# A change to a kernel

A Trainium2 kernel in Tile for eight cores. Each change is traced through the code before it is run; then its result is given, and at the end why.

## The inputs

From the reference program:

~~~python
kernel_name = 'mk_seq_preln_d1_jaxref_r4_0d9228'
~~~

The reference program's inputs, by name, type and shape, before any split over the cores:

~~~text
L0_attn_x: bfloat16 [2, 2048, 256]
L0_attn_Wq: bfloat16 [256, 256]
L0_attn_bq: bfloat16 [256]
L0_attn_Wk: bfloat16 [256, 256]
L0_attn_bk: bfloat16 [256]
L0_attn_Wv: bfloat16 [256, 256]
L0_attn_bv: bfloat16 [256]
L0_attn_Wo: bfloat16 [256, 256]
L0_attn_bo: bfloat16 [256]
L0_attn_nrope_freq: bfloat16 [1]
L0_ffn_gate_w: bfloat16 [8, 256]
L0_ffn_w_up: bfloat16 [8, 768, 256]
L0_ffn_w_down: bfloat16 [8, 256, 384]
L0_ffn_sg_gate: bfloat16 [384, 256]
L0_ffn_sg_up: bfloat16 [384, 256]
L0_ffn_sg_down: bfloat16 [256, 384]
~~~

## The kernel

This version passes the check below.

~~~python
import math
import numpy as np
from concourse import mybir
from concourse.libnrt import (
    PhysicalAddress,
    get_dma_mask_from_physical,
    logical_to_physical_core_id,
)
import concourse.bass as bass
BF = mybir.dt.bfloat16
F32 = mybir.dt.float32
U32 = mybir.dt.uint32
AF = mybir.ActivationFunctionType
ALU = mybir.AluOpType
ET = mybir.EngineType
AX = mybir.AxisListType
I32 = mybir.dt.int32
L_MIN = 1e-20
L_MAX = 1e30
SLOTS = 128
GUARD = (ET.PE, ET.Activation, ET.DVE, ET.Pool, ET.SP)
ALL8 = ("core_a", "core_b", "hbm")
GROUPS = [list(range(8))]
EPS = 1e-5
PI_LO = 3.1415925
def input_shard_spec():
    return {
        "L0_attn_x": ("core_a", ("core_b", "hbm"), None),
        "L0_ffn_w_up": (ALL8, None, None),
        "L0_ffn_w_down": (ALL8, None, None),
    }
def rank_address(arm, rank):
    logical = arm.logical - arm.logical % 8 + rank
    phys = logical_to_physical_core_id(logical, arm.node_id_4, trn_type="TRN2")
    return PhysicalAddress.from_phys(phys, node_id=arm.node_id_4)
def send_to(cc, arm, rank, out_ap, in_ap, sem):
    pa = rank_address(arm, rank)
    mask = get_dma_mask_from_physical(arm.pa.phys, pa.phys)
    cc.remote_dma(
        out_ap,
        in_ap,
        remote_sem=sem,
        pid=pa.pnc,
        routing_id=pa.rid,
        dma_engine_mask=mask,
    )
def arrivals_at(arm, rank, senders):
    me = rank_address(arm, rank)
    return sum(bin(get_dma_mask_from_physical(rank_address(arm, r).phys, me.phys)).count("1") for r in senders)
def kernel(tc, ins, outs):
    nc = tc.nc
    x_d = ins["L0_attn_x"]
    out = outs[0]
    part = np.arange(128)
    d = part % 64
    spatial = d >= 32
    j = (d - 32) % 16
    cols = np.zeros((128, 4), np.float32)
    cols[:, 0] = np.where(spatial, -j / 16.0, 0.0)
    cols[:, 1] = np.where(spatial, 2.0 * math.pi / 2047.0 * (1 - 3e-7), 0.0)
    cols[:, 2] = np.where(d < 48, 1.0, -1.0)
    cols[:, 3] = -math.pi / 2
    cols_d = nc.inline_tensor(cols, name="rope_cols")
    off_d = nc.inline_tensor(
        np.repeat(np.arange(4, dtype=np.float32)[:, None] * 512, 128, 1), name="rope_off")
    ident_d = nc.inline_tensor(np.eye(128).astype(mybir.dt.np(BF)), name="ident")
    tri = np.concatenate([np.triu(np.ones((128, 128))), np.tile(np.arange(1, SLOTS + 1), (128, 1))], 1)
    tri_d = nc.inline_tensor(tri.astype(mybir.dt.np(BF)), name="tri")
    with (
        tc.sbuf_pool(name="const", bufs=1) as cp,
        tc.sbuf_pool(name="work", bufs=1) as wp,
        tc.psum_pool(name="ps", bufs=1) as pp,
        tc.manual_schedule(engines={ET.PE, ET.Activation, ET.DVE}),
    ):
        def big(name, dt=F32):
            w = 512 if dt == F32 else 1024
            return pp.tile([128, 2, w], dt, name=name, tag="sc", bufs=3)
        def acc_tile(name, dt=F32):
            return pp.tile([128, 512 if dt == F32 else 1024], dt, name=name, tag="acc", bufs=2)
        x_sb = cp.tile([128, 4, 256], BF, name="x_sb")
        xr = x_d[0].rearrange("(a p) e -> p a e", p=128)
        freq = cp.tile([128, 1], BF, name="freq")
        rcol = cp.tile([128, 4], F32, name="rcol")
        ident = cp.tile([128, 128], BF, name="ident_b")
        wqk = cp.tile([128, 2, 2, 256], BF, name="wqk")
        wv = cp.tile([128, 2, 256], BF, name="wv")
        wo = cp.tile([128, 2, 256], BF, name="wo")
        brow = cp.tile([1, 2, 256], BF, name="brow")
        bvc = cp.tile([128, 2], BF, name="bvc")
        bob = cp.tile([128, 256], BF, name="bob")
        gate = cp.tile([8, 256], BF, name="gate")
        raw_up = cp.tile([128, 2, 6, 256], BF, name="raw_up")
        raw_dn = cp.tile([128, 2, 2, 384], BF, name="raw_dn")
        offc = cp.tile([128, 1], F32, name="offc")
        nc.sync.dma_start(out=x_sb[:, 0:2], in_=xr[:, 0:2])
        nc.scalar.dma_start(out=freq[:], in_=ins["L0_attn_nrope_freq"][None, :].to_broadcast([128, 1]))
        nc.sync.dma_start(out=x_sb[:, 2:4], in_=xr[:, 2:4])
        nc.scalar.dma_start(out=rcol[:], in_=cols_d[:, :])
        nc.scalar.dma_start(out=ident[:], in_=ident_d[:, :])
        def load_row(i, n):
            nc.sync.dma_start(out=brow[:, i], in_=ins[n][None, :])
        def load_kp(t, n):
            nc.sync.dma_start(out=t, in_=ins[n][:, :].rearrange("(k p) e -> p k e", p=128))
        load_kp(wqk[:, 0], "L0_attn_Wk")
        load_kp(wqk[:, 1], "L0_attn_Wq")
        load_row(0, "L0_attn_bk")
        load_row(1, "L0_attn_bq")
        load_kp(wv[:], "L0_attn_Wv")
        nc.sync.dma_start(out=raw_up[:, 0], in_=ins["L0_ffn_w_up"][0].rearrange("(f p) e -> p f e", p=128))
        nc.sync.dma_start(out=raw_dn[:, 0], in_=ins["L0_ffn_w_down"][0].rearrange("(k p) f -> p k f", p=128))
        nc.sync.dma_start(out=bvc[:], in_=ins["L0_attn_bv"][:].rearrange("(k p) -> p k", p=128))
        nc.sync.dma_start(out=raw_up[:, 1, 0:3], in_=ins["L0_ffn_sg_gate"][:, :].rearrange("(f p) e -> p f e", p=128))
        nc.sync.dma_start(out=raw_up[:, 1, 3:6], in_=ins["L0_ffn_sg_up"][:, :].rearrange("(f p) e -> p f e", p=128))
        nc.sync.dma_start(out=raw_dn[:, 1], in_=ins["L0_ffn_sg_down"][:, :].rearrange("(k p) f -> p k f", p=128))
        load_kp(wo[:], "L0_attn_Wo")
        nc.sync.dma_start(out=bob[:], in_=ins["L0_attn_bo"][None, :].to_broadcast([128, 256]))
        nc.sync.dma_start(out=gate[:], in_=ins["L0_ffn_gate_w"][:, :])
        tri = cp.tile([128, 128 + SLOTS], BF, name="tri_b")
        nc.sync.dma_start(out=tri[:], in_=tri_d[:, :])
        slot = tri[:, 128:128 + SLOTS]
        ones = cp.tile([128, 512], BF, name="ones")
        nc.vector.memset(ones[:], 1.0)
        def warm(n):
            wt = acc_tile("warm")
            for _ in range(n):
                nc.tensor.matmul(wt[:], ones[:, 0:128], ones[:], start=True, stop=True)
        warm(11)
        nc.scalar.preload_act_table(AF.Silu)
        th = cp.tile([128, 1], F32, name="th")
        nc.scalar.activation(th[:], freq[:], AF.Tanh, scale=0.5)
        mhalf = cp.tile([128, 2], F32, name="mhalf")
        pos = cp.tile([128, 512], F32, name="pos")
        iota8 = cp.tile([128, 8], F32, name="iota8")
        def rstd_of(var_ap, n, name):
            ve = wp.tile([128, n], F32, name=name + "_ve", bufs=2)
            nc.vector.tensor_scalar(ve[:], var_ap, EPS, None, ALU.add)
            r = wp.tile([128, n], F32, name=name + "_r", bufs=2)
            nc.gpsimd.tensor_tensor(r[:], ve[:], mhalf[:, 0:n], ALU.pow)
            return r
        wsw = cp.tile([128, 2, 2, 256], BF, name="wsw")
        def swap_cols(src, dst, eng):
            s = src.rearrange("p (g t c) -> p g t c", t=2, c=16)
            t = dst.rearrange("p (g t c) -> p g t c", t=2, c=16)
            eng(t[:, :, 0], s[:, :, 1])
            eng(t[:, :, 1], s[:, :, 0])
        mv = cp.tile([128, 4, 2], F32, name="mv")
        xn = cp.tile([128, 4, 256], BF, name="xn")
        xnT = cp.tile([128, 2, 512], BF, name="xnT")
        u = cp.tile([128, 512], F32, name="u")
        ua = cp.tile([128, 512], F32, name="ua")
        sin_t = cp.tile([128, 512], BF, name="sin_t")
        cos_t = cp.tile([128, 512], BF, name="cos_t")
        swap_cols(wqk[:, 0].rearrange("p k e -> p (k e)"), wsw[:, 0].rearrange("p k e -> p (k e)"), nc.scalar.copy)
        rs = []
        bsw = cp.tile([1, 2, 256], BF, name="bsw")
        base = cp.tile([128, 1], F32, name="base")
        invf = cp.tile([128, 1], F32, name="invf")
        invs = cp.tile([128, 1], F32, name="invs")
        uoff = cp.tile([128, 1], F32, name="uoff")
        with tc.manual_schedule(engines={ET.Pool}):
            nc.gpsimd.memset(mhalf[:], -0.5)
            pid = nc.gpsimd.partition_id()
            nc.gpsimd.dma_start(out=offc[:], in_=off_d[bass.ds(pid % 4, 1), :].rearrange("a p -> p a"))
            nc.gpsimd.iota(pos[:], pattern=[[1, 512]], base=0, channel_multiplier=0, allow_small_or_imprecise_dtypes=True)
            for hh in range(2):
                sts = []
                for t in (hh * 2, hh * 2 + 1):
                    st = wp.tile([128, 6], F32, name="st", bufs=4)
                    nc.vector.bn_stats(st[:], x_sb[:, t])
                    sts.append(st)
                for t in (hh * 2, hh * 2 + 1):
                    nc.vector.bn_aggr(mv[:, t], sts[t % 2][:])
                rs.append(rstd_of(mv[:, hh * 2:hh * 2 + 2, 1], 2, "ln1"))
                if hh == 0:
                    nc.vector.tensor_scalar(base[:], th[:], 1700.0, 10000.0, ALU.mult, ALU.add)
                    nc.gpsimd.tensor_tensor(invf[:], base[:], rcol[:, 0:1], ALU.pow)
            nc.gpsimd.iota(iota8[:], pattern=[[1, 8]], base=0, channel_multiplier=0, allow_small_or_imprecise_dtypes=True)
            swap_cols(brow[:, 0:2].rearrange("p a e -> p (a e)"), bsw[:].rearrange("p a e -> p (a e)"), nc.gpsimd.tensor_copy)
            swap_cols(wqk[:, 1].rearrange("p k e -> p (k e)"), wsw[:, 1].rearrange("p k e -> p (k e)"), nc.gpsimd.tensor_copy)
        bcol = cp.tile([128, 8], F32, name="bcol")
        def bias_columns():
            bps = bank("bps")
            for i in range(2):
                for m in range(2):
                    c = (i * 2 + m) * 2
                    nc.tensor.matmul(bps[:, c:c + 1], brow[:, i, m * 128:(m + 1) * 128], ones[0:1, 0:1], start=True, stop=True)
                    nc.tensor.matmul(bps[:, c + 1:c + 2], bsw[:, i, m * 128:(m + 1) * 128], ones[0:1, 0:1], start=True, stop=True)
            nc.vector.tensor_copy(bcol[:], bps[:, 0:8])
        def hs(hh):
            return slice(hh * 256, hh * 256 + 256)
        def transpose_half(hh):
            r1 = rs[hh]
            tp = acc_tile("tp", BF)
            for q in range(2):
                t = hh * 2 + q
                nc.vector.tensor_scalar(xn[:, t], x_sb[:, t], mv[:, t, 0:1], r1[:, q:q + 1], ALU.subtract, ALU.mult)
                for k in range(2):
                    nc.tensor.transpose(tp[:, k * 256 + q * 128:k * 256 + (q + 1) * 128], xn[:, t, k * 128:(k + 1) * 128], ident[:])
            return tp
        def evac_half(hh, tp):
            nc.scalar.copy(xnT[:, :, hs(hh)], tp[:, 0:512].rearrange("p (k q) -> p k q", k=2))
        kv0 = [cp.tile([128, 1552], BF, name=f"kv0{s}") for s in range(4)]
        k1 = [cp.tile([128, 512], BF, name=f"k1{s}") for s in range(4)]
        kT = [[t[:, 0:512] for t in kv0], [t[:] for t in k1]]
        vv = [t[:, 512:1552].rearrange("p (c h e) -> p c h e", c=4, h=4) for t in kv0]
        qT = cp.tile([128, 2, 512], BF, name="qT")
        nc.gpsimd.memset(vv[0][:, :, :, 64:65], 1.0)
        def project(i, m, hh, ps):
            for v, w in enumerate((wqk, wsw)):
                for k in range(2):
                    nc.tensor.matmul(ps[v], w[:, i, k, m * 128:(m + 1) * 128], xnT[:, k, hs(hh)], start=(k == 0), stop=(k == 1))
            return ps
        def rope(ps, i, m, cs, dst, add=None, act=False):
            c = (i * 2 + m) * 2
            n = cs.stop - cs.start
            ta = wp.tile([128, 512], BF, name="ta", bufs=4)
            tb = wp.tile([128, 512], BF, name="tb", bufs=4)
            for v, (t, tab) in ((1, (tb, sin_t)), (0, (ta, cos_t))):
                if act:
                    pa = wp.tile([128, 512], BF, name="pa", bufs=4)
                    nc.scalar.activation(pa[:, 0:n], ps[v], AF.Identity, bias=bcol[:, c + v:c + v + 1])
                    nc.vector.tensor_tensor(t[:, 0:n], pa[:, 0:n], tab[:, cs], ALU.mult)
                else:
                    nc.vector.scalar_tensor_tensor(t[:, 0:n], ps[v], bcol[:, c + v:c + v + 1], tab[:, cs], ALU.add, ALU.mult)
            def final():
                (add or nc.vector).tensor_tensor(dst[:, cs], ta[:, 0:n], tb[:, 0:n], ALU.add)
            return final
        def two(ps):
            return ps[:, 0:256], ps[:, 256:512]
        def big_bank(name):
            return big(name)[:, 0]
        def bank(name):
            return big(name)[:, 0]
        def kT0(m):
            return kT[m][0]
        def own_v(a, eng):
            vps = acc_tile(f"vps{a}")
            for t in (a * 2, a * 2 + 1):
                for k in range(2):
                    nc.tensor.matmul(vps[:, (t % 2) * 256:(t % 2 + 1) * 256], xnT[:, k, t * 128:(t + 1) * 128], wv[:, k], start=(k == 0), stop=(k == 1))
            eng(vv[0][:, a * 2:a * 2 + 2, :, 0:64], vps[:].rearrange("p (b h e) -> p b h e", b=2, h=4))
        tp0 = transpose_half(0)
        nc.vector.tensor_tensor(invs[:], invf[:], rcol[:, 1:2], ALU.mult)
        nc.vector.tensor_scalar(uoff[:], offc[:], invs[:], -PI_LO, ALU.mult, ALU.add)
        nc.vector.tensor_scalar(u[:], pos[:], invs[:], uoff[:], ALU.mult, ALU.add)
        evac_half(0, tp0)
        nc.scalar.activation(sin_t[:], u[:], AF.Sin, scale=rcol[:, 2:3])
        warm(2)
        pk00 = project(0, 0, 0, two(bank("pk00")))
        tp1 = transpose_half(1)
        nc.vector.scalar_tensor_tensor(ua[:], u[:], -1.0, u[:], ALU.mult, ALU.max)
        bias_columns()
        nc.scalar.activation(cos_t[:], ua[:], AF.Sin, bias=rcol[:, 3:4])
        evac_half(1, tp1)
        pq00 = project(1, 0, 0, two(bank("pq00")))
        nc.scalar.preload_act_table(AF.Exp)
        rope(pk00, 0, 0, hs(0), kT0(0))()
        rope(pq00, 1, 0, hs(0), qT[:, 0])()
        own_v(0, nc.scalar.copy)
        own_v(1, nc.scalar.copy)
        pk01 = project(0, 0, 1, two(bank("pk01")))
        rope(pk01, 0, 0, hs(1), kT0(0))()
        pq01 = project(1, 0, 1, two(bank("pq01")))
        rope(pq01, 1, 0, hs(1), qT[:, 0])()
        def own_k1(hh):
            rope(project(0, 1, hh, two(acc_tile(f"pk1{hh}"))), 0, 1, hs(hh), kT0(1))()
        def own_q1(hh):
            rope(project(1, 1, hh, two(acc_tile(f"pq1{hh}"))), 1, 1, hs(hh), qT[:, 1])()
        def exchange(bufs, stream):
            with tc.collective(replica_groups=GROUPS, shared_outs=[bufs[s][:] for s in (1, 2, 3)], sems=3, stream=stream) as cc:
                for arm in tc.SwitchCoreId([ET.Pool], n=256):
                    r = arm.logical % 8
                    for s in (1, 2, 3):
                        send_to(cc, arm, r // 4 * 4 + (r - s) % 4, bufs[s][:], bufs[0][:], cc.sems[s - 1])
                for s in (1, 2, 3):
                    cc.wait_inc(cc.sems[s - 1], 16, acquire=[bufs[s][:]])
        wt_own = cp.tile([128, 2304], BF, name="wt_own")
        wt_sh = cp.tile([128, 2304], BF, name="wt_sh")
        wt_all = cp.tile([128, 8, 2304], BF, name="wt_all")
        def tr_up(which, dst, k):
            tp = acc_tile("tw", BF) if which == 0 else big("tw", BF)[:, 0]
            for f in range(6):
                nc.tensor.transpose(tp[:, f * 128:(f + 1) * 128], raw_up[:, which, f, k * 128:(k + 1) * 128], ident[:])
            nc.vector.tensor_copy(dst[:, k * 768:(k + 1) * 768], tp[:, 0:768])
        def tr_down(which, dst):
            tp = acc_tile("tw2", BF) if which == 0 else big("tw2", BF)[:, 0]
            for f in range(3):
                for k in range(2):
                    c = (f * 2 + k) * 128
                    nc.tensor.transpose(tp[:, c:c + 128], raw_dn[:, which, k, f * 128:(f + 1) * 128], ident[:])
            nc.vector.tensor_copy(dst[:, 1536:2304], tp[:, 0:768])
        def gather_weights():
            with tc.collective(replica_groups=GROUPS, shared_outs=[wt_all[:]], sems=1, stream="w") as cc:
                inc = cc.remote_dma_broadcast_einops(wt_all[:], wt_own[:], remote_sem=cc.sems[0], repeat="R p f -> S p R f")
                cc.wait_inc(cc.sems[0], inc, acquire=[wt_all[:]])
        gateT = cp.tile([128, 2, 8], BF, name="gateT")
        def tr_gate():
            gps = big("gps", BF)[:, 0]
            for k in range(2):
                nc.tensor.transpose(gps[:, k * 8:(k + 1) * 8], gate[:, k * 128:(k + 1) * 128], ident[0:8, 0:8])
            nc.vector.tensor_copy(gateT[:].rearrange("p k e -> p (k e)"), gps[:, 0:16])
        def scores(half, m, s, c2, warmup=0):
            sc = big("sc")
            for _ in range(warmup):
                nc.tensor.matmul(sc[:, 0], ones[:, 0:128], ones[:], start=True, stop=True)
            for kc in range(2):
                for jj in range(2):
                    nc.tensor.matmul(
                        sc[:, jj, kc * 256:(kc + 1) * 256],
                        kT[m][s][jj * 64:(jj + 1) * 64, (c2 * 2 + kc) * 128:(c2 * 2 + kc + 1) * 128],
                        qT[jj * 64:(jj + 1) * 64, m, half * 256:(half + 1) * 256],
                        start=True, stop=True)
            return sc
        def exps(sc, s):
            if s == 0:
                p = wp.tile([128, 2, 512], BF, name="p0", bufs=8)
            else:
                p = wp.tile([128, 2, 512], BF, name="p", bufs=6)
            nc.scalar.activation(p[:], sc[:], AF.Exp, scale=0.125)
            return p
        def attn_av(acc, p, m, s, c2, first, last):
            for kc in range(2):
                for jj in range(2):
                    for qt in range(2):
                        f = first and kc == 0 and jj == 0 and qt == 0
                        nc.tensor.matmul(
                            acc[:, qt, jj],
                            p[:, jj, kc * 256 + qt * 128:kc * 256 + (qt + 1) * 128],
                            vv[s][:, c2 * 2 + kc, m * 2 + jj],
                            start=f, stop=(last and kc == 1), skip_group_check=True)
        ao = [cp.tile([128, 2, 4, 64], BF, name=f"ao{h}") for h in range(2)]
        lsum = [cp.tile([128, 2, 2, 2], F32, name=f"lsum{h}") for h in range(2)]
        xb = cp.tile([128, 4, 256], F32, name="xb")
        def residual():
            bw = big("bw")[:, 0]
            for k in range(2):
                nc.tensor.matmul(bw[:, 0:256], bvc[:, k:k + 1].to_broadcast([128, 128]), wo[:, k], start=(k == 0), stop=(k == 1))
            bsum = cp.tile([128, 256], F32, name="bsum")
            nc.vector.tensor_tensor(bsum[:], bw[:, 0:256], bob[:], ALU.add)
            for t in range(4):
                nc.gpsimd.tensor_tensor(xb[:, t], x_sb[:, t], bsum[:], ALU.add)
        def normalise(half, m, acc):
            nc.vector.tensor_copy(lsum[half][:, :, m], acc[:, :, :, 64])
            rl = wp.tile([128, 2, 2, 1], F32, name="rl", bufs=2)
            nc.vector.reciprocal(rl[:, :, :, 0], lsum[half][:, :, m])
            nc.vector.tensor_tensor(ao[half][:, :, m * 2:m * 2 + 2], acc[:, :, :, 0:64], rl[:].to_broadcast([128, 2, 2, 64]), ALU.mult)
        fins = {key: cp.tile([128, 8, w], BF, name=f"fin{key[0]}{key[1]}") for key, w in (((0, 0), 512), ((1, 0), 256), ((1, 1), 256))}
        class Half:
            pass
        def chain(half):
            h = Half()
            h.x2 = cp.tile([128, 2, 256], F32, name=f"x2_{half}")
            h.xT = cp.tile([128, 2, 256], BF, name=f"xT_{half}")
            h.comb = cp.tile([128, 2, 8], F32, name=f"comb_{half}")
            h.xn2 = cp.tile([128, 2, 256], BF, name=f"xn2_{half}")
            h.pos = cp.tile([128, 2, 8], F32, name=f"pos_{half}")
            h.fits = cp.tile([1, 2], F32, name=f"fits_{half}")
            h.scratch = None
            def misc(name, dt=F32):
                if h.scratch is not None:
                    return h.scratch[:, 0] if dt == F32 else h.scratch[:, 0].bitcast(dt)
                if half == 0:
                    return big(name, dt)[:, 0]
                return acc_tile(name, dt)
            def stage_wo_t():
                tp = misc("tp2", BF)
                for k in range(2):
                    for qt in range(2):
                        nc.tensor.transpose(tp[:, k * 256 + qt * 128:k * 256 + (qt + 1) * 128], ao[half][:, qt, k * 2:k * 2 + 2].rearrange("p h e -> p (h e)"), ident[:])
                h.aoT = wp.tile([128, 2, 256], BF, name="aoT", bufs=2)
                nc.vector.tensor_copy(h.aoT[:].rearrange("p k q -> p (k q)"), tp[:, 0:512])
            def stage_wo():
                ps = misc("ops")
                for qt in range(2):
                    o = ps[:, qt * 256:(qt + 1) * 256]
                    for k in range(2):
                        nc.tensor.matmul(o, h.aoT[:, k, qt * 128:(qt + 1) * 128], wo[:, k], start=(k == 0), stop=(k == 1))
                mv2 = wp.tile([128, 2, 2], F32, name="mv2", bufs=2)
                nc.vector.tensor_tensor(h.x2[:].rearrange("p a b -> p (a b)"), ps[:], xb[:, half * 2:half * 2 + 2].rearrange("p a b -> p (a b)"), ALU.add)
                for qt in range(2):
                    st = wp.tile([128, 6], F32, name="st", bufs=4)
                    nc.vector.bn_stats(st[:], h.x2[:, qt])
                    nc.vector.bn_aggr(mv2[:, qt], st[:])
                h.mv2, h.r2 = mv2, rstd_of(mv2[:, :, 1], 2, "ln2")
            def stage_xn():
                mv2, r2 = h.mv2, h.r2
                for qt in range(2):
                    nc.vector.tensor_scalar(h.xn2[:, qt], h.x2[:, qt], mv2[:, qt, 0:1], r2[:, qt:qt + 1], ALU.subtract, ALU.mult)
            def stage_xt():
                tp = misc("tp3", BF)
                for k in range(2):
                    for qt in range(2):
                        nc.tensor.transpose(tp[:, k * 256 + qt * 128:k * 256 + (qt + 1) * 128], h.xn2[:, qt, k * 128:(k + 1) * 128], ident[:])
                nc.vector.tensor_copy(h.xT[:].rearrange("p k q -> p (k q)"), tp[:, 0:512])
            def stage_gate():
                lg = misc("lg")
                for qt in range(2):
                    for k in range(2):
                        nc.tensor.matmul(lg[:, qt * 8:(qt + 1) * 8], h.xT[:, k, qt * 128:(qt + 1) * 128], gateT[:, k], start=(k == 0), stop=(k == 1))
                lgs = wp.tile([128, 2, 8], F32, name="lgs", bufs=2)
                nc.vector.tensor_copy(lgs[:].rearrange("p a b -> p (a b)"), lg[:, 0:16])
                mx = wp.tile([128, 2, 8], F32, name="mx", bufs=2)
                mi = wp.tile([128, 2, 8], U32, name="mi", bufs=2)
                for qt in range(2):
                    nc.vector.max(mx[:, qt], lgs[:, qt])
                dl = wp.tile([128, 2], F32, name="dl", bufs=2)
                nc.vector.tensor_tensor(dl[:], mx[:, :, 0], mx[:, :, 1], ALU.subtract)
                h.tw = wp.tile([128, 2], F32, name="tw", bufs=2)
                h.dl = dl
                for qt in range(2):
                    nc.vector.max_index(mi[:, qt], mx[:, qt], lgs[:, qt])
                mf = wp.tile([128, 2, 2, 1], F32, name="mf", bufs=2)
                nc.vector.tensor_copy(mf[:, :, :, 0], mi[:, :, 0:2])
                oh = wp.tile([128, 2, 2, 8], F32, name="oh", bufs=2)
                nc.vector.tensor_tensor(oh[:], iota8[:, None, None, :].to_broadcast([128, 2, 2, 8]), mf[:].to_broadcast([128, 2, 2, 8]), ALU.is_equal)
                h.oh = oh
                h.sel = wp.tile([128, 2, 8], BF, name="sel", bufs=2)
                nc.vector.tensor_tensor(h.sel[:], oh[:, :, 0], oh[:, :, 1], ALU.add)
            def stage_route():
                ps = misc("cum")
                nc.tensor.matmul(ps[:, 0:8], tri[:, 0:128], h.sel[:, 0], start=True, stop=True)
                nc.tensor.matmul(ps[:, 8:16], ones[:, 0:128], h.sel[:, 0], start=True, stop=False)
                nc.tensor.matmul(ps[:, 8:16], tri[:, 0:128], h.sel[:, 1], start=False, stop=True)
                for qt in range(2):
                    nc.tensor.matmul(ps[0:1, 16:24], ones[:, 0:1], h.sel[:, qt], start=(qt == 0), stop=(qt == 1))
                nc.vector.tensor_tensor(h.pos[:].rearrange("p a b -> p (a b)"), ps[:, 0:16], h.sel[:].rearrange("p a b -> p (a b)"), ALU.mult)
                nc.vector.reduce_max(h.fits[:, 0:1], ps[0:1, 16:24], AX.X)
                nc.vector.tensor_scalar(h.fits[:, 1:2], h.fits[:, 0:1], float(SLOTS), None, ALU.is_le)
            def stage_comb():
                oh = h.oh
                nc.scalar.activation(h.tw[:], h.dl[:], AF.Tanh, scale=0.5)
                w12 = wp.tile([128, 2, 2, 1], F32, name="w12", bufs=2)
                nc.vector.tensor_scalar(w12[:, :, 0, 0], h.tw[:], 0.5, 0.5, ALU.mult, ALU.add)
                nc.vector.tensor_scalar(w12[:, :, 1, 0], h.tw[:], -0.5, 0.5, ALU.mult, ALU.add)
                nc.vector.tensor_tensor(oh[:], oh[:], w12[:].to_broadcast([128, 2, 2, 8]), ALU.mult)
                nc.vector.tensor_tensor(h.comb[:], oh[:, :, 0], oh[:, :, 1], ALU.add)
            h.route = stage_route
            h.wo_t, h.wo, h.xn, h.xt, h.gate, h.comb_ = stage_wo_t, stage_wo, stage_xn, stage_xt, stage_gate, stage_comb
            return h
        halves = [chain(h) for h in range(2)]
        flags = [cp.tile([1, 1], I32, name=f"flag{h}") for h in range(3)]
        goods, loaded = {}, {}
        def check_sums(half):
            l = lsum[half][:].rearrange("p a b c -> p (a b c)")
            lo = wp.tile([128, 8], F32, name="lo", bufs=2)
            goods[half] = wp.tile([128, 8], BF, name="good", bufs=2)
            nc.vector.tensor_scalar(lo[:], l, L_MIN, None, ALU.is_ge)
            nc.vector.scalar_tensor_tensor(goods[half][:], l, L_MAX, lo[:], ALU.is_le, ALU.mult)
        def count_sums(half, tile):
            ps = tile("chk")
            nc.tensor.matmul(ps[0:1, 0:8], ones[:, 0:1], goods[half][:], start=True, stop=True)
            cnt = wp.tile([1, 1], F32, name="cnt", bufs=2)
            nc.vector.reduce_sum(cnt[:], ps[0:1, 0:8], AX.X)
            if half == 0:
                nc.vector.tensor_copy(flags[half][:], cnt[:])
            else:
                nc.vector.tensor_tensor(flags[half][:], cnt[:], halves[0].fits[:, 1:2], ALU.mult)
        def fetch_flag(half):
            loaded[half] = nc.values_load(
                flags[half][0:1, 0:1], engines=GUARD, min_val=0, max_val=1024,
                skip_runtime_bounds_check_because="the flag is a count of 1024 comparisons")
        def guard(half, after=()):
            with tc.If(loaded[half] >= 1024, preferred_fallthrough_block=False) as safe:
                pass
            with safe.Else():
                x = big("exact")
                exact_attention(half, x)
                halves[half].scratch = x
                for st in after:
                    st(x) if st.__name__ == "redo" else st()
                halves[half].scratch = None
        def exact_attention(half, x):
            xf = x[:].rearrange("p a b -> p (a b)")
            xh = x[:, 0].bitcast(BF)
            ks = [wp.tile([128, 2, 512], BF, name="p0", bufs=8) for _ in range(2)]
            def load_k(m):
                for s in range(4):
                    nc.gpsimd.tensor_copy(ks[s // 2][:, s % 2], kT[m][s])
            def half_row(qs, jj, b):
                rows = slice(jj * 64, (jj + 1) * 64)
                for i in range(2):
                    nc.tensor.matmul(x[:, i], qs[rows], ks[b][rows, i], start=True, stop=True)
            load_k(0)
            with tc.For_i(0, 2, 1) as m:
                with tc.For_i(0, 2, 1) as qt:
                    qs = wp.tile([128, 128], BF, name="xqs", bufs=1)
                    nc.vector.tensor_copy(qs[:], qT[:, bass.ds(m, 1), bass.ds(qt * 128 + half * 256, 128)].rearrange("p a q -> p (a q)"))
                    mx = wp.tile([128, 4], F32, name="xmx", bufs=1)
                    av = wp.tile([128, 2, 65], F32, name="xav", bufs=1)
                    nc.vector.memset(av[:], 0.0)
                    pr = {}
                    for jj in range(2):
                        for b in range(2):
                            half_row(qs, jj, b)
                            nc.vector.reduce_max(mx[:, b:b + 1], xf, AX.X)
                        nc.vector.tensor_tensor(mx[:, 2:3], mx[:, 0:1], mx[:, 1:2], ALU.max)
                        nc.vector.tensor_scalar(mx[:, 3:4], mx[:, 2:3], -0.125, None, ALU.mult)
                        for b in (1, 0):
                            if b == 0:
                                half_row(qs, jj, b)
                            pr[jj, b] = wp.tile([128, 2, 512], BF, name="p0", bufs=8)
                            nc.scalar.activation(pr[jj, b][:].rearrange("p a b -> p (a b)"), xf, AF.Exp, bias=mx[:, 3:4], scale=0.125)
                    with tc.For_i(0, 4, 1) as cc:
                        for jj in range(2):
                            pt = wp.tile([128, 512], BF, name="ta", bufs=4)
                            for s in range(4):
                                nc.tensor.transpose(xh[:, s * 128:(s + 1) * 128], pr[jj, s // 2][:, s % 2, bass.ds(cc * 128, 128)], ident[:])
                            nc.vector.tensor_copy(pt[:], xh[:, 0:512])
                            for s in range(4):
                                nc.tensor.matmul(x[:, 1, 0:65], pt[:, s * 128:(s + 1) * 128],
                                                 vv[s][:, bass.ds(cc, 1), bass.ds(m * 2 + jj, 1)].rearrange("p a h e -> p (a h e)"), start=(s == 0), stop=(s == 3))
                            nc.vector.tensor_tensor(av[:, jj], av[:, jj], x[:, 1, 0:65], ALU.add)
                    rl = wp.tile([128, 2, 1], F32, name="xrl", bufs=1)
                    nc.vector.reciprocal(rl[:], av[:, :, 64:65])
                    nc.vector.tensor_tensor(ao[half][:, bass.ds(qt, 1), bass.ds(m * 2, 2)].rearrange("p a h e -> p (a h) e"), av[:, :, 0:64], rl[:].to_broadcast([128, 2, 64]), ALU.mult)
                load_k(1)
        order = [(h, m, 0, c) for m in range(2) for h in range(2) for c in range(2)]
        order += [(h, m, s, c) for h in range(2) for s in (1, 2, 3) for m in range(2) for c in range(2)]
        fillers = {
            0: [lambda: exchange(kv0, "kv")],
            1: [lambda: exchange(k1, "k1")],
            4: [lambda: tr_up(0, wt_own, 0)],
            5: [lambda: tr_up(0, wt_own, 1)],
            6: [lambda: tr_down(0, wt_own), gather_weights],
            11: [lambda: tr_up(1, wt_sh, 0)],
            13: [lambda: tr_up(1, wt_sh, 1)],
            15: [lambda: tr_down(1, wt_sh)],
            16: [tr_gate],
            17: [residual],
        }
        def clear_fin(key):
            nc.vector.memset(fins[key][:, 1:8], 0.0)
        for k, key in ((7, (0, 0)), (9, (1, 0)), (10, (1, 1))):
            fillers.setdefault(k, []).append(lambda key=key: clear_fin(key))
        hA, hB = halves
        fillers.setdefault(20, []).append(lambda: check_sums(0))
        fillers.setdefault(23, []).append(lambda: count_sums(0, big_bank))
        fillers.setdefault(28, []).append(lambda: fetch_flag(0))
        for k, st in ((21, hA.wo_t), (22, hA.wo), (24, hA.xn), (26, hA.xt), (27, hA.gate), (29, hA.route), (29, hA.comb_)):
            fillers.setdefault(k, []).append(st)
        LOOK = 2
        n = len(order)
        sc_q, p_q, accs = {}, {}, {}
        def emit_scores(i):
            sc_q[i] = scores(*order[i], warmup={2: 1, 4: 1, 5: 1}.get(i, 0))
        own_at = {8: (0, 0, 0), 9: (0, 0, 1), 10: (0, 1, 0), 11: (0, 1, 1), 22: (1, 0, 0), 24: (1, 0, 1), 26: (1, 1, 0), 28: (1, 1, 1)}
        def emit_av(i):
            h, m, s, c = order[i]
            first = (h, m) not in accs
            if first:
                accs[(h, m)] = acc_tile("acc")[:, 0:260].rearrange("p (a b e) -> p a b e", a=2, b=2)
            last = s == 3 and c == 1
            attn_av(accs[(h, m)], p_q[i], m, s, c, first, last)
            if last and i < n - 1:
                normalise(h, m, accs[(h, m)])
        for i in range(LOOK):
            emit_scores(i)
        own_k1(0)
        own_q1(0)
        early = {0: lambda: own_k1(1), 1: lambda: own_q1(1)}
        for i in range(n):
            p_q[i] = exps(sc_q[i], order[i][2])
            if i + LOOK < n:
                emit_scores(i + LOOK)
            if i in early:
                early[i]()
            if i >= 1 and order[i - 1][2]:
                emit_av(i - 1)
            if i in own_at:
                h_, m_, c_ = own_at[i]
                emit_av(order.index((h_, m_, 0, c_)))
            for f in fillers.get(i, []):
                f()
            if i == n - 3:
                guard(0, (hA.wo_t, hA.wo, hA.xn, hA.xt, hA.gate, hA.route, hA.comb_))
        dst_all = out[:, :, :].flatten_outer_dims().rearrange("(r h t p) e -> h p r t e", r=8, h=2, t=2, p=128)
        def finish(half, qts, yp):
            c0, c1 = qts[0] * 256, (qts[-1] + 1) * 256
            fin = fins[(half, qts[0])]
            nc.vector.tensor_tensor(fin[:, 0], yp[:, c0:c1], halves[half].x2[:].rearrange("p a b -> p (a b)")[:, c0:c1], ALU.add)
            with tc.collective(replica_groups=GROUPS, shared_outs=[fin[:, 1:8]], sems=1, stream=f"fin{half}{qts[0]}") as cc:
                for arm in tc.SwitchCoreId([ET.Pool], n=256):
                    r = arm.logical % 8
                    if r == 0:
                        cc.wait_entry_barrier(synchronizes=[])
                        cc.wait_inc(cc.sems[0], arrivals_at(arm, 0, range(1, 8)), acquire=[fin[:, 1:8]])
                    else:
                        send_to(cc, arm, 0, fin[:, r], fin[:, 0], cc.sems[0])
            for i, t in enumerate(qts):
                nc.sync.dma_start(out=dst_all[half][:, :, t], in_=fin[:, :, i * 256:(i + 1) * 256])
        blocks = [("s", 0, 0), ("s", 0, 1)] + [("e", 0, e) for e in range(8)]
        blocks += [("s", 1, 0)] + [("e", 1, e) for e in range(8)] + [("s", 1, 1)]
        yps, P, xsT, PT, hv, gus, yes, prep_tile = {}, {}, {}, {}, {}, {}, {}, {}
        def yp_of(h):
            if h not in yps:
                yps[h] = acc_tile("yp")
                return yps[h], True
            return yps[h], False
        def onehots(pos, comb):
            p = wp.tile([128, 2, SLOTS], BF, name="oneh", bufs=3)
            pw = wp.tile([128, 2, SLOTS], BF, name="onehw", bufs=3)
            for qt in range(2):
                nc.vector.tensor_scalar(p[:, qt], slot, pos(qt), None, ALU.is_equal)
            for qt in range(2):
                nc.vector.tensor_scalar(pw[:, qt], slot, pos(qt), comb(qt), ALU.is_equal, ALU.mult)
            return p, pw
        def gather(h, p, pw, bank_):
            for k in range(2):
                for qt in range(2):
                    nc.tensor.matmul(bank_[:, k * SLOTS:(k + 1) * SLOTS], h.xn2[:, qt, k * 128:(k + 1) * 128], p[:, qt], start=(qt == 0), stop=(qt == 1))
            tp = bank_[:, 256:512].bitcast(BF)
            for qt in range(2):
                nc.tensor.transpose(tp[0:SLOTS, qt * 128:(qt + 1) * 128], pw[:, qt], ident[:])
            xg = wp.tile([128, 2, SLOTS], BF, name="xg", bufs=4)
            nc.vector.tensor_copy(xg[:].rearrange("p k q -> p (k q)"), bank_[:, 0:2 * SLOTS])
            pt = wp.tile([SLOTS, 256], BF, name="pt", bufs=6)
            nc.scalar.copy(pt[:], tp[0:SLOTS, 0:256])
            return xg, pt
        def swiglu(w, xin, wd, gu):
            guf = gu[:].rearrange("p a b -> p (a b)")
            for part_ in range(2):
                for f in range(3):
                    c0, o0 = part_ * 384 + f * 128, (part_ * 3 + f) * wd
                    for k in range(2):
                        nc.tensor.matmul(guf[:, o0:o0 + wd], w[:, k * 768 + c0:k * 768 + c0 + 128], xin(k), start=(k == 0), stop=(k == 1))
            s = wp.tile([128, 384], BF, name="s", bufs=4)
            hh = wp.tile([128, 384], BF, name="h", bufs=4)
            nc.scalar.activation(s[:, 0:3 * wd], guf[:, 0:3 * wd], AF.Silu)
            nc.vector.tensor_tensor(hh[:, 0:3 * wd], s[:, 0:3 * wd], guf[:, 3 * wd:6 * wd], ALU.mult)
            return hh
        def down_slots(w, hh, gu):
            y = gu[0:SLOTS, 1, 256:512]
            for f in range(3):
                nc.tensor.matmul(y, hh[:, f * SLOTS:(f + 1) * SLOTS], w[:, 1536 + f * 256:1536 + (f + 1) * 256], start=(f == 0), stop=(f == 2))
            ye = wp.tile([SLOTS, 256], BF, name="ye", bufs=4)
            nc.scalar.copy(ye[:], y)
            return ye
        def scatter_qt(yp, pt, ye, qt, stop):
            nc.tensor.matmul(yp[:, qt * 256:(qt + 1) * 256], pt[:, qt * 128:(qt + 1) * 128], ye[:], start=False, stop=stop, skip_group_check=True)
        def overflow(half, x):
            h = halves[half]
            with tc.For_i(0, 8, 1) as e:
                wb = wp.tile([128, 2304], BF, name="wb", bufs=1)
                nc.vector.tensor_copy(wb[:], wt_all[:, bass.ds(e, 1)].rearrange("p a c -> p (a c)"))
                pe = wp.tile([128, 2], F32, name="ope", bufs=1)
                we = wp.tile([128, 2], F32, name="owe", bufs=1)
                nc.vector.tensor_copy(we[:], h.comb[:, :, bass.ds(e, 1)].rearrange("p q a -> p (q a)"))
                nc.vector.tensor_copy(pe[:], h.pos[:, :, bass.ds(e, 1)].rearrange("p q a -> p (q a)"))
                for _ in range((255 + SLOTS) // SLOTS - 1):
                    nc.vector.tensor_scalar(pe[:], pe[:], -float(SLOTS), None, ALU.add)
                    p, pw = onehots(lambda qt: pe[:, qt:qt + 1], lambda qt: we[:, qt:qt + 1])
                    xg, pt = gather(h, p, pw, x[:, 0])
                    hh = swiglu(wb, lambda k: xg[:, k], SLOTS, x)
                    ye = down_slots(wb, hh, x)
                    for qt in range(2):
                        scatter_qt(yps[half], pt, ye, qt, False)
        def overflow_guard(half):
            with tc.If(loaded[2] >= 1, preferred_fallthrough_block=False) as safe:
                pass
            with safe.Else():
                overflow(half, big("over"))
        def make_onehots(b):
            _, half, e = b
            h = halves[half]
            P[b] = onehots(lambda qt: h.pos[:, qt, e:e + 1], lambda qt: h.comb[:, qt, e:e + 1])
        def prep(b):
            _, half, e = b
            if e % 2 == 0:
                prep_tile[half] = big("prep")
            xsT[b], PT[b] = gather(halves[half], *P[b], prep_tile[half][:, e % 2])
        def up(b):
            kind, half, i = b
            gus[b] = big("gu")
            if kind == "s":
                hv[b] = swiglu(wt_sh, lambda k: halves[half].xT[:, k, i * 128:(i + 1) * 128], 128, gus[b])
            else:
                hv[b] = swiglu(wt_all[:, i], lambda k: xsT[b][:, k], SLOTS, gus[b])
        def down(b):
            kind, half, i = b
            if kind == "e":
                yes[b] = down_slots(wt_all[:, i], hv[b], gus[b])
                return
            yp, first = yp_of(half)
            for f in range(3):
                nc.tensor.matmul(yp[:, i * 256:(i + 1) * 256], hv[b][:, f * 128:(f + 1) * 128], wt_sh[:, 1536 + f * 256:1536 + (f + 1) * 256],
                                 start=(first and f == 0), stop=(b == blocks[-1] and f == 2), skip_group_check=True)
            if b == blocks[-1]:
                finish(half, [1], yp)
        def scatter(b):
            kind, half, e = b
            if kind == "s":
                return
            yp, _ = yp_of(half)
            for qt in range(2):
                scatter_qt(yp, PT[b], yes[b], qt, e == 7 and (half, qt) != (1, 1))
            if e == 7:
                finish(half, [0, 1] if half == 0 else [0], yp)
        def fits_flag():
            nc.vector.tensor_copy(flags[2][:], hB.fits[:, 1:2])
        def redo(x):
            overflow(0, x)
        steps = {
            0: [lambda: count_sums(1, acc_tile)],
            1: [lambda: fetch_flag(1)],
            2: [lambda: guard(1, (silu_table, redo)), hB.wo_t],
            3: [hB.wo],
            4: [hB.xn],
            5: [hB.xt],
            6: [hB.gate],
            7: [hB.route, hB.comb_, fits_flag],
            9: [lambda: fetch_flag(2)],
            12: [lambda: overflow_guard(1)],
        }
        silu_table = lambda: nc.scalar.preload_act_table(AF.Silu)
        silu_table()
        make_onehots(blocks[2])
        make_onehots(blocks[3])
        up(blocks[0])
        emit_av(n - 1)
        normalise(1, 1, accs[(1, 1)])
        check_sums(1)
        prep(blocks[2])
        last = len(blocks) - 1
        for i, b in enumerate(blocks):
            if i < last:
                up(blocks[i + 1])
            if i == last:
                scatter(blocks[i - 1])
            down(b)
            if 0 < i < last:
                scatter(blocks[i - 1])
            if i + 3 <= last and blocks[i + 3][0] == "e":
                prep(blocks[i + 3])
            for st in steps.get(i, []):
                st()
            if i + 4 <= last and blocks[i + 4][0] == "e":
                make_onehots(blocks[i + 4])
~~~

## The check

Each version is built for the chip and then run in the instruction-level simulator with its race detector on. The run must end, and the outputs must be finite and agree with the reference within bounds. A version can fail by a data race, a semaphore race, a deadlock, NaN or inf, wrong values, a read of memory that it has not written, or a refusal by the build. The simulator fills memory that was never written with NaN and refuses most reads of bytes that still belong to an earlier tile. Tile gives a tile its slot at its first write; tiles of one tag take their slots in the order in which the code first writes them, while other ready work may be reordered; a deadlock over slots is found when the kernel is built.

## Change 1, to the kernel above

~~~diff
--- before.py
+++ after.py
@@ -17,7 +17,7 @@
 I32 = mybir.dt.int32
 L_MIN = 1e-20
 L_MAX = 1e30
-SLOTS = 128
+SLOTS = 32
 GUARD = (ET.PE, ET.Activation, ET.DVE, ET.Pool, ET.SP)
 ALL8 = ("core_a", "core_b", "hbm")
 GROUPS = [list(range(8))]
~~~

### Trace

1. One hunk: `SLOTS = 128` becomes `SLOTS = 32`. It alters the inline table `tri` (128+32 columns), the view `slot`, the threshold of `fits`, the tiles `oneh`, `onehw`, `xg`, `pt` and `ye`, the column offsets in `gather`, `swiglu` and `down_slots`, and the trip count in `overflow`. The PSUM tags are `sc` and `acc`; no semaphore is named.

2. Table: `np.tile(np.arange(1, SLOTS + 1), (128, 1))` gives 1..32, so `tri_d` is [128,160], as is `tri_b`. `slot = tri[:, 128:160]` lies wholly inside bytes the DMA writes.

3. Capacity: a half has 256 tokens with two experts each, so 512 picks over 8 experts average 64. The largest count is at least 64, hence `fits` = 0 for both halves on every core. `flags[1]` = count times 0 = 0, so `guard(1, (silu_table, redo))` runs its Else: `exact_attention(1)`, then `overflow(0, x)`. `flags[2]` = 0 sends `overflow_guard(1)` into `overflow(1, ...)`. The fallback code is now certain to run.

4. Are all tokens covered? The main pass takes positions 1..32. `(255 + 32)//32 - 1` = 7 further trips. Trip 1 subtracts 32 and matches 33..64; a middle trip, the fourth, 129..160; the seventh 225..256. Unselected tokens hold 0 and go negative, never equal to 1..32. No token is lost or doubled.

5. Shapes: `gather` writes columns 0:32 and 32:64, and the transpose of `pw[:, qt]` [128,32] fills `tp[0:32, ...]`, unit step and even length. `pt` [32,256] and `ye` [32,256] meet in `scatter_qt` with contraction 32 at partition 0. `swiglu` puts six pieces at 0,32,...,160 and multiplies 0:96 by 96:192. `down_slots` writes `gu[0:32, 1, 256:512]`. All reads match written columns.

6. Bank conflict? In `overflow`, `gather` and `swiglu` share `x[:, 0]`. Previously `swiglu` columns 0:512 overwrote `tp` at 256:512; now 0:192 misses those bytes while `nc.scalar.copy(pt[:], ...)` may still read them. The Trainium skill on PSUM says that different columns of one bank and quadrant still collide. Tile tracks same-bank accesses of two engines within one tensor, so the matmul waits for the copy though the bytes differ.

7. Accumulation: `yps[0]` is opened by block 0 with start, and block 1 finds clear bits at 256:512 and overwrites. `redo` runs in step 2, after both. For half 1 the step 12 overflow follows block 10's start; columns 256:512 are first overwritten by a scatter, then added to, and block 19 adds last without start. The Trainium skill's PSUM page gives that clear-bit rule. The narrow groups in `swiglu` are opened and closed one after another.

8. Slots: do seven trips exhaust tags? At step 2, `pt` of blocks 2, 3, 4, 5 are live out of 6, `xg` of 4, 5 out of 4, `ye` of block 2 out of 4, `h` of block 3 out of 4. `oneh` is empty, because block 6's is made after the steps. Two or more are free per tag and each trip's tiles end within it. A strict ring would ask for block 2's `pt` on trip three. The `acc` tag answers this: with `yps[0]` live, `chk`, `tp2` and `ops` are all taken from the other of 2 slots, impossible in a ring. Free slots are reused, so no cycle. At step 12 the live set is the same.

9. Is `exact_attention(1)` sound? `ks` 2 plus `pr` 4 fit in 8 `p0` slots. After the maximum, `x` still holds b=1, exponentiated first; b=0 is recomputed. `vv` column 64 carries ones sent with `kv0[0]`. `av` is zeroed for each query tile, and `ao[1]` is rewritten before `hB.wo_t`. `silu_table` is reloaded afterwards.

10. Weighing: tiles only shrink, operands stay legal, and the fallback finishes the remaining slots. The riskiest access is the `pt` copy beside `swiglu` in one bank, closed by same-bank tracking. The residual risk is the seldom-run Else code. The forecast is a pass, slower.

Verdict before the run: it passes the check (chance of passing: 84 in 100).

### Result

The version deadlocked.

~~~text
concourse.bass_interp.DeadlockException: Deadlock detected!
Tile xg_3054 (needed by I-2916, BassTileConditionalBlock from kernel.py::463) is waiting for a slot of tag 'xg' (without tag= or offset=, a tile's tag is its name) of pool 'work' (bufs=4); only 2 of that tag's slots are held (by xg_2867, xg_2912), but this control-flow block can't start until as many are free as its body uses.
If the tiles on a line above must be live at the same time, raise bufs= for their tag or give some of them another tag.
Core 0, ins I-3322, InstMatmult from kernel.py::369 deadlocked waiting for instruction I-3017, InstTensorTensor from kernel.py::515 to complete in instruction I-3322
Core 0, ins I-3322, InstMatmult from kernel.py::369 deadlocked waiting for instruction I-2916, BassTileConditionalBlock from kernel.py::463 to start in instruction I-3322
Core 0, ins I-3323, InstMatmult from kernel.py::369 deadlocked waiting for instruction I-3017, InstTensorTensor from kernel.py::515 to complete in instruction I-3323
Core 0, ins I-3323, InstMatmult from kernel.py::369 deadlocked waiting for instruction I-3322, InstMatmult from kernel.py::369 to start in instruction I-3323
Core 0, ins I-3324, InstMatmult from kernel.py::369 deadlocked waiting for instruction I-3323, InstMatmult from kernel.py::369 to start in instruction I-3324
Core 0, ins I-3325, InstMatmult from kernel.py::369 deadlocked waiting for instruct
~~~

## Trying a fix

The message says conditional block I-2916 cannot start: its body includes `xg_3054`, `xg` has four slots, and `xg_2867` and `xg_2912` hold two. The block is likely `guard(1, (silu_table, redo))` at step 2, where the xg tiles of blocks 4 and 5 await `up`. The Python loop in `overflow` had (255+128)//128-1 = 1 trip; `SLOTS = 32` makes it 287//32-1 = 7. Seven unrolled trips create seven xg tiles, so the body reserves more than the two free slots. The holders are released only by code after the block. Step 8 of the trace assumed reuse of free slots trip by trip. The repair chosen keeps all seven trips while the body of `overflow` names one tile per tag. A runtime loop does so for both guards and also for `pt`, `ye`, `s` and `h`. The message is cut after I-3325.

~~~diff
--- before.py
+++ after.py
@@ -647,5 +647,5 @@
                 nc.vector.tensor_copy(we[:], h.comb[:, :, bass.ds(e, 1)].rearrange("p q a -> p (q a)"))
                 nc.vector.tensor_copy(pe[:], h.pos[:, :, bass.ds(e, 1)].rearrange("p q a -> p (q a)"))
-                for _ in range((255 + SLOTS) // SLOTS - 1):
+                with tc.For_i(0, (255 + SLOTS) // SLOTS - 1, 1):
                     nc.vector.tensor_scalar(pe[:], pe[:], -float(SLOTS), None, ALU.add)
                     p, pw = onehots(lambda qt: pe[:, qt:qt + 1], lambda qt: we[:, qt:qt + 1])
~~~

The body again creates one tile each of `xg`, `pt`, `ye`, `oneh` and `onehw`, as it did with 128 slots, so two free xg slots suffice. `pe` is written before the inner loop and lowered by 32 in place on every pass, as `av` is carried through a loop in `exact_attention`. That function already nests three loops. What remains is the fallback code, now certain to run, whose values may hide a second fault; a pass is still likelier. Chance of passing: 82 in 100.

The patched version passed the check.

The pass confirms that one tile per tag in `overflow`'s loop body lets the block start; it does not test `pt`, `ye`, `s` or `h` singly, and the patched version was not run on a chip. The patch cures the fault for the check and keeps `SLOTS = 32` and all seven trips. It gives up overlap between trips, since a `For_i` back edge is a full barrier by default. Raising `bufs=` for `xg`, `pt`, `ye` and `h` is another place, not tried.

## Why change 1 failed

The message itself gives the deciding rule: slots for a control-flow block are reckoned before it starts, from what its whole body uses. With 128 slots `overflow` unrolled a single trip, so its one `xg` fitted in the two free slots. Under `manual_schedule` the `up` calls that release the held tiles are queued on PE behind the block, so neither side can move.

On a chip. The build stops while the instructions are being ordered, so no program exists and nothing reaches a chip.

The trace in hindsight. Step 8 found the right place and the right counts (`xg` 2 of 4, `pt` 4 of 6, `ye` 1 of 4), and "Two or more are free per tag and each trip's tiles end within it" is true as well. The false sentence is the conclusion, "Free slots are reused, so no cycle": the block needs the slots that its body uses free before it starts. The same conclusion is carried to step 12, where the live set is indeed the same. Its ring argument over the `acc` tag concerns straight code and says nothing of block entry.

Seven `gather` calls against two free `xg` slots were countable from the printed code. `pt` has the same shape, seven made and two free; whether it would block by itself was not run. The patched version, with the trips in a `For_i`, has one of each per body.

Step 10's "Tiles only shrink" is true of widths but omits that the number of tiles in the body grew. Step 3's emphasis on the Else running is beside the point for this failure, since the build stops whichever arm would be taken. It matters for the patched version, whose pass bears out that the fallback finishes the remaining positions.

To carry over. When a constant sets the trip count of a Python loop unrolled inside a Tile conditional or loop body, count the tiles of each tag that the body makes. Compare that with the slots free at block entry. Where the body makes more than are free, it may be unable to start, and it deadlocks if the holders are released only by instructions ordered after the block.
